# A change to a kernel

A Trainium2 kernel in Tile. Each change is traced through the code before it is run; then its result is given, and at the end why.

## The inputs

From the reference program:

~~~python
kernel_name = 'mk_xattn_ffn_d2_seqx_r4_8e1316'
~~~

The reference program's inputs, by name, type and shape:

~~~text
x: float32 [16, 112, 256]
ctx_1024: float32 [16, 375, 256]
mask_1x1xSxS2_ff0: float32 [1, 1, 112, 375]
mask_BxS_bk1: bool [16, 112]
L0_xattn_wq: float32 [256, 256]
L0_xattn_wk: float32 [256, 256]
L0_xattn_wv: float32 [256, 256]
L0_xattn_wo: float32 [256, 256]
L0_ffn_wr: float32 [8, 256]
L0_ffn_w1: float32 [8, 256, 1024]
L0_ffn_b1: float32 [8, 1024]
L0_ffn_w2: float32 [8, 1024, 256]
L0_ffn_b2: float32 [8, 256]
L1_ffn_gate_w: float32 [256, 8]
L1_ffn_w1: float32 [8, 256, 1024]
L1_ffn_w2: float32 [8, 1024, 256]
L1_ffn_w3: float32 [8, 256, 1024]
~~~

## The kernel

This version passes the check below.

~~~python
from contextlib import ExitStack
import concourse.bass as bass
import concourse.tile as tile
from concourse import mybir
from concourse.masks import make_identity
from concourse._compat import with_exitstack
F32 = mybir.dt.float32
I32 = mybir.dt.int32
U32 = mybir.dt.uint32
U8 = mybir.dt.uint8
AF = mybir.ActivationFunctionType
ALU = mybir.AluOpType
AX = mybir.AxisListType
PSUM = bass.MemoryType.PSUM
DRAM = bass.MemoryType.DRAM
B, S, S2, D = 16, 112, 375, 256
H, HD = 16, 16
E, F = 8, 1024
KC = D // 128
FC = F // 128
NK, KT = 3, 125
T = B * S
TOP_K = 2
CAP = max(8, int(max(1, T * TOP_K // E) * 1.25))
NJ = CAP // S
ROWS = E * CAP
G = 4
EPS = 1e-5
NEG_BIG = 1.0e9
BIG = 3.0e38
JITTER2 = 0.02
assert CAP == NJ * S and S2 == NK * KT
@with_exitstack
def xattn_ffn_kernel(ctx: ExitStack, tc: tile.TileContext, a: dict, out: bass.AP):
    nc = tc.nc
    const = ctx.enter_context(tc.tile_pool(name="const", bufs=1))
    dram = ctx.enter_context(tc.tile_pool(name="dram", bufs=1, space=DRAM))
    wpool = ctx.enter_context(tc.tile_pool(name="wpool", bufs=3))
    small = ctx.enter_context(tc.tile_pool(name="small", bufs=2))
    ident = const.tile([128, 128], F32, name="ident")
    make_identity(nc, ident)
    ones = const.tile([S, S], F32, name="ones")
    nc.gpsimd.memset(ones, 1.0)
    before = const.tile([S, S], F32, name="before")
    nc.gpsimd.affine_select(
        out=before, in_=ones, pattern=[[1, S]], compare_op=ALU.is_gt, fill=0.0, base=0, channel_multiplier=-1
    )
    iota8 = const.tile([S, E], F32, name="iota8")
    nc.gpsimd.iota(iota8, pattern=[[1, E]], base=0, channel_multiplier=0, allow_small_or_imprecise_dtypes=True)
    spare = const.tile([S, 1], F32, name="spare")
    nc.gpsimd.iota(spare, pattern=[[0, 1]], base=ROWS, channel_multiplier=1, allow_small_or_imprecise_dtypes=True)
    eps = const.tile([128, 1], F32, name="eps")
    nc.gpsimd.memset(eps, EPS)
    zeros = const.tile([128, D], F32, name="zeros")
    nc.gpsimd.memset(zeros, 0.0)
    xg = dram.tile([ROWS + S, D], F32, name="xg")
    yg = dram.tile([ROWS + S, D], F32, name="yg")
    x = const.tile([S, B, D], F32, name="x")
    nc.sync.dma_start(out=x, in_=a["x"].rearrange("b s d -> s b d"))
    gates = const.tile([S, B, TOP_K], F32, name="gates")
    dest = const.tile([S, B, TOP_K], I32, name="dest")
    macc = const.tile([S, B + 1, E], F32, name="macc")
    nc.gpsimd.memset(macc[:, 0, :], 0.0)
    bias1 = const.tile([S, B], F32, name="bias1")
    wrT = const.tile([128, KC, E], F32, name="wrT")
    gw = const.tile([128, KC, E], F32, name="gw")
    b1T = const.tile([128, E, FC], F32, name="b1T")
    w_te = const.tile([S, B, E], F32, name="w_te")
    mv4 = const.tile([S, B, 2], F32, name="mv4")
    def w_in(src, e, name):
        t = wpool.tile([128, KC, F], F32, tag="w", name=f"{name}_{e}")
        nc.sync.dma_start(out=t, in_=src[e].rearrange("(k p) f -> p k f", p=128))
        return t
    def w_out(src, e, name, pool=wpool):
        t = pool.tile([128, FC, D], F32, tag="w", name=f"{name}_{e}")
        nc.sync.dma_start(out=t, in_=src[e].rearrange("(k p) d -> p k d", p=128))
        return t
    def stats(mv, j, xt):
        st = small.tile([S, 6], F32, tag="st", name="st")
        nc.vector.bn_stats(out=st, in_=xt)
        nc.vector.bn_aggr(out=mv[:, j, :], in_=st)
    def rstd_of(mv, n):
        r = small.tile([S, n], F32, tag=f"rstd{n}", name="rstd")
        nc.scalar.activation(r, mv[:, :, 1], AF.Sqrt, bias=eps[:S])
        nc.vector.reciprocal(r, r)
        return r
    def normed(pool, mv, rstd, j, xt, tag, bufs=2):
        xn = pool.tile([S, D], F32, tag=tag, name=tag, bufs=bufs)
        nc.vector.tensor_scalar(xn, xt, mv[:, j, 0:1], rstd[:, j : j + 1], ALU.subtract, ALU.mult)
        return xn
    def transposed(psum, tag, dst, src):
        ps = psum.tile([128, KC, S], F32, tag=tag, name="ps_t")
        for k in range(KC):
            nc.tensor.transpose(ps[:, k, :], src[:, k * 128 : (k + 1) * 128], ident[:S, :S])
        nc.scalar.copy(dst, ps)
    def top2(lg):
        srt = small.tile([S, G, 8], F32, tag="srt", name="srt")
        ind = small.tile([S, G, 8], U32, tag="ind", name="ind")
        for j in range(G):
            nc.vector.max(srt[:, j, :], lg[:, j, :])
            nc.vector.max_index(ind[:, j, :], srt[:, j, :], lg[:, j, :])
        num = small.tile([S, G, TOP_K], F32, tag="num", name="num")
        nc.vector.tensor_copy(num, ind[:, :, 0:TOP_K])
        oh = small.tile([S, G, TOP_K, E], F32, tag="oh", name="oh")
        full = [S, G, TOP_K, E]
        nc.vector.tensor_tensor(
            oh,
            iota8.unsqueeze(1).unsqueeze(1).to_broadcast(full),
            num.unsqueeze(3).to_broadcast(full),
            ALU.is_equal,
        )
        return srt, num, oh
    cstack = ExitStack()
    cpool = cstack.enter_context(tc.tile_pool(name="cpool", bufs=1))
    c_nat = [cpool.tile([KT, NK, D], F32, name=f"c_{b}") for b in range(B)]
    c_T = [cpool.tile([128, KC, S2], F32, name=f"cT_{b}") for b in range(B)]
    with tc.tile_pool(name="aw", bufs=1) as aw, tc.tile_pool(name="ap", bufs=2) as ap, tc.tile_pool(
        name="ps_sc", bufs=4, space=PSUM
    ) as ps_sc, tc.tile_pool(name="ps_t", bufs=2, space=PSUM) as ps_t, tc.tile_pool(
        name="ps_a", bufs=1, space=PSUM
    ) as ps_a:
        wq = aw.tile([128, KC, D], F32, name="wq")
        wk = aw.tile([128, KC, D], F32, name="wk")
        wv = aw.tile([128, KC, D], F32, name="wv")
        wo = aw.tile([128, KC, D], F32, name="wo")
        nmask = aw.tile([S, S2], F32, name="nmask")
        mrow = aw.tile([B, S], U8, name="mrow")
        wr_nat = aw.tile([E, D], F32, name="wr_nat")
        b1_nat = aw.tile([E * FC, 128], F32, name="b1_nat")
        def load_c(b):
            nc.sync.dma_start(out=c_nat[b], in_=a["ctx_1024"][b].rearrange("(c p) d -> p c d", p=KT))
        for t, n in ((wq, "wq"), (wk, "wk")):
            nc.scalar.dma_start(out=t, in_=a[f"L0_xattn_{n}"].rearrange("(k p) f -> p k f", p=128))
        load_c(0)
        for t, n in ((wv, "wv"), (wo, "wo")):
            nc.scalar.dma_start(out=t, in_=a[f"L0_xattn_{n}"].rearrange("(k p) f -> p k f", p=128))
        nc.sync.dma_start(out=nmask, in_=a["mask_1x1xSxS2_ff0"][0, 0])
        load_c(1)
        nc.sync.dma_start(out=mrow, in_=a["mask_BxS_bk1"])
        nc.sync.dma_start(out=wr_nat, in_=a["L0_ffn_wr"])
        nc.sync.dma_start(out=gw, in_=a["L1_ffn_gate_w"].rearrange("(k p) e -> p k e", p=128))
        nc.sync.dma_start(out=b1_nat, in_=a["L0_ffn_b1"].rearrange("e (k p) -> (e k) p", p=128))
        for b in range(2, B):
            load_c(b)
        nc.sync.dma_start(
            out=xg[0:ROWS, :].rearrange("(p r) d -> p r d", p=128),
            in_=zeros.unsqueeze(1).to_broadcast([128, ROWS // 128, D]),
        )
        nc.sync.dma_start(out=yg[ROWS : ROWS + S, :], in_=zeros[:S, :])
        w1_next, w2_next = w_in(a["L0_ffn_w1"], 0, "w1"), w_out(a["L0_ffn_w2"], 0, "w2")
        wqp = aw.tile([128, KC, 2, D], F32, name="wqp")
        nc.gpsimd.memset(wqp, 0.0)
        for k in range(KC):
            for p in range(2):
                nc.gpsimd.tensor_copy(
                    wqp[:, k, p, :].rearrange("q (h two d) -> q h two d", two=2, d=HD)[:, :, p, :],
                    wq[:, k, :].rearrange("q (h two d) -> q h two d", two=2, d=HD)[:, :, p, :],
                )
        nc.vector.tensor_scalar(nmask, nmask, -1.0, None, ALU.mult)
        mv1 = aw.tile([S, B, 2], F32, name="mv1")
        for b in range(B):
            stats(mv1, b, x[:, b, :])
        rstd1 = aw.tile([S, B], F32, name="rstd1")
        nc.scalar.activation(rstd1, mv1[:, :, 1], AF.Sqrt, bias=eps[:S])
        nc.vector.reciprocal(rstd1, rstd1)
        mrow_f = aw.tile([B, S], F32, name="mrow_f")
        nc.vector.tensor_copy(mrow_f, mrow)
        psm = ps_t.tile([128, 512], F32, tag="t", name="psm")
        nc.tensor.transpose(psm[:S, :B], mrow_f, ident[:B, :B])
        nc.vector.tensor_scalar(bias1, psm[:S, :B], NEG_BIG, -NEG_BIG, ALU.mult, ALU.add)
        psr = ps_t.tile([128, 512], F32, tag="t", name="psr")
        for k in range(KC):
            nc.tensor.transpose(psr[:, k * E : (k + 1) * E], wr_nat[:, k * 128 : (k + 1) * 128], ident[:E, :E])
        nc.vector.tensor_copy(wrT, psr[:, : KC * E].rearrange("p (k e) -> p k e", e=E))
        psb = ps_t.tile([128, 512], F32, tag="t", name="psb")
        nc.tensor.transpose(psb[:, : E * FC], b1_nat, ident[: E * FC, : E * FC])
        nc.vector.tensor_copy(b1T, psb[:, : E * FC].rearrange("p (e k) -> p e k", k=FC))
        QB = 2
        qTs, kTs, vs, mv2s = {}, {}, {}, {}
        def prep_q(g):
            xnT = ap.tile([128, KC, QB * S], F32, tag="xnT", name="xnT")
            for j in range(QB):
                xn = normed(ap, mv1, rstd1, g * QB + j, x[:, g * QB + j, :], "xn")
                transposed(ps_t, "t", xnT[:, :, j * S : (j + 1) * S], xn)
            qT = ap.tile([128, KC, 2, QB * S], F32, tag="qT", name="qT")
            for c in range(KC):
                for p in range(2):
                    ps = ps_a.tile([128, QB * S], F32, tag="m", name="ps_q")
                    for k in range(KC):
                        nc.tensor.matmul(
                            ps,
                            wqp[:, k, p, c * 128 : (c + 1) * 128],
                            xnT[:, k, :],
                            start=(k == 0),
                            stop=(k == KC - 1),
                        )
                    nc.scalar.mul(qT[:, c, p, :], ps, -1.0 / HD**0.5)
            qTs[g] = qT
        def prep_c(b):
            for k in range(KC):
                ps = ps_t.tile([128, S2], F32, tag="t", name="ps_c")
                for c in range(NK):
                    nc.tensor.transpose(
                        ps[:, c * KT : (c + 1) * KT], c_nat[b][:, c, k * 128 : (k + 1) * 128], ident[:KT, :KT]
                    )
                nc.scalar.copy(c_T[b][:, k, :], ps)
        def prep_kv(b):
            kT = ap.tile([128, KC, S2], F32, tag="kT", name="kT")
            for c in range(KC):
                ps = ps_a.tile([128, S2], F32, tag="m", name="ps_k")
                for k in range(KC):
                    nc.tensor.matmul(
                        ps,
                        wk[:, k, c * 128 : (c + 1) * 128],
                        c_T[b][:, k, :],
                        start=(k == 0),
                        stop=(k == KC - 1),
                    )
                nc.scalar.copy(kT[:, c, :], ps)
            v = ap.tile([KT, NK, D], F32, tag="v", name="v")
            for c in range(NK):
                ps = ps_a.tile([KT, D], F32, tag="m", name="ps_v")
                for k in range(KC):
                    nc.tensor.matmul(
                        ps,
                        c_T[b][:, k, c * KT : (c + 1) * KT],
                        wv[:, k, :],
                        start=(k == 0),
                        stop=(k == KC - 1),
                    )
                nc.vector.tensor_copy(v[:, c, :], ps)
            kTs[b], vs[b] = kT, v
        def scores(b, c, p, nmx, ssum):
            qT, kT = qTs[b // QB], kTs[b]
            q0 = (b % QB) * S
            ps = []
            for i in range(4):
                r = slice(32 * i, 32 * i + 32)
                t = ps_sc.tile([S, S2], F32, tag="sc", name="ps_s")
                nc.tensor.matmul(t, qT[r, c, p, q0 : q0 + S], kT[r, c, :], start=True, stop=True)
                ps.append(t)
            got = []
            for i in range(4):
                h = 8 * c + 2 * i + p
                s = ap.tile([S, S2], F32, tag="s", name="s", bufs=6)
                nc.vector.tensor_tensor_reduce(
                    out=s,
                    in0=ps[i],
                    in1=nmask,
                    scale=1.0,
                    scalar=BIG,
                    op0=ALU.add,
                    op1=ALU.min,
                    accum_out=nmx[:, h : h + 1],
                )
                nc.scalar.activation(
                    s, s, AF.Exp, bias=nmx[:, h : h + 1], scale=-1.0, accum_out=ssum[:, h : h + 1]
                )
                got.append((h, s))
            return got
        def values(b, got, av):
            for n, (h, s) in enumerate(got):
                pt = ps_t.tile([KT, NK, S], F32, tag="t", name="ps_at")
                for c in range(NK):
                    nc.tensor.transpose(pt[:, c, :], s[:, c * KT : (c + 1) * KT], ident[:S, :S])
                aT = ap.tile([KT, NK, S], F32, tag="aT", name="aT", bufs=3)
                if n % 2:
                    nc.scalar.copy(aT, pt)
                else:
                    nc.vector.tensor_copy(aT, pt)
                for c in range(NK):
                    nc.tensor.matmul(
                        av[:, h * HD : (h + 1) * HD],
                        aT[:, c, :],
                        vs[b][:, c, h * HD : (h + 1) * HD],
                        start=(c == 0),
                        stop=(c == NK - 1),
                    )
        def finish_attn(b, av, ssum):
            rs = ap.tile([S, H], F32, tag="rs", name="rs")
            nc.vector.reciprocal(rs, ssum)
            o = ap.tile([S, D], F32, tag="o", name="o")
            nc.vector.tensor_tensor(
                o.rearrange("s (h d) -> s h d", d=HD),
                av.rearrange("s (h d) -> s h d", d=HD),
                rs.unsqueeze(2).to_broadcast([S, H, HD]),
                ALU.mult,
            )
            oT = ap.tile([128, KC, S], F32, tag="oT", name="oT")
            transposed(ps_t, "t", oT, o)
            ps = ps_a.tile([S, D], F32, tag="m", name="ps_o")
            for k in range(KC):
                nc.tensor.matmul(ps, oT[:, k, :], wo[:, k, :], start=(k == 0), stop=(k == KC - 1))
            nc.vector.tensor_tensor(x[:, b, :], ps, x[:, b, :], ALU.add)
            g = b // G
            if b % G == 0:
                mv2s[g] = small.tile([S, G, 2], F32, tag="mv", name="mv2")
            stats(mv2s[g], b % G, x[:, b, :])
            if b % G == G - 1:
                route0(g)
        def route0(g):
            rstd = rstd_of(mv2s[g], G)
            psl = ps_a.tile([S, G, E], F32, tag="m", name="ps_l")
            xns = []
            for j in range(G):
                xn = normed(ap, mv2s[g], rstd, j, x[:, g * G + j, :], "xn2", 6)
                xns.append(xn)
                xT = ap.tile([128, KC, S], F32, tag="oT", name="xT")
                transposed(ps_t, "t", xT, xn)
                for k in range(KC):
                    nc.tensor.matmul(
                        psl[:, j, :], xT[:, k, :], wrT[:, k, :], start=(k == 0), stop=(k == KC - 1)
                    )
            lg = small.tile([S, G, E], F32, tag="lg", name="lg")
            nc.vector.tensor_copy(lg, psl)
            srt, num, oh = top2(lg)
            t0 = g * G
            e2 = small.tile([S, G], F32, tag="e2", name="e2")
            nc.vector.tensor_tensor(e2, srt[:, :, 1], srt[:, :, 0], ALU.subtract)
            nc.scalar.activation(e2, e2, AF.Exp)
            den = small.tile([S, G], F32, tag="den", name="den")
            nc.vector.tensor_scalar(den, e2, 1.0, None, ALU.add)
            nc.vector.reciprocal(gates[:, t0 : t0 + G, 0], den)
            nc.vector.tensor_tensor(gates[:, t0 : t0 + G, 1], e2, gates[:, t0 : t0 + G, 0], ALU.mult)
            m = small.tile([S, G, E], F32, tag="m", name="m")
            nc.vector.tensor_tensor(m, oh[:, :, 0, :], oh[:, :, 1, :], ALU.add)
            for j in range(G):
                nc.vector.tensor_tensor(macc[:, t0 + j + 1, :], macc[:, t0 + j, :], m[:, j, :], ALU.add)
            psp = ps_a.tile([S, G, E], F32, tag="m", name="ps_p")
            nc.tensor.matmul(psp, before, m, start=True, stop=False)
            nc.tensor.matmul(psp, ones, macc[:, t0 : t0 + G, :], start=False, stop=True)
            pr = small.tile([S, G, TOP_K, E], F32, tag="pr", name="pr")
            nc.vector.tensor_tensor(pr, oh, psp.unsqueeze(2).to_broadcast([S, G, TOP_K, E]), ALU.mult)
            pos = small.tile([S, G, TOP_K], F32, tag="pos", name="pos")
            nc.vector.tensor_reduce(pos, pr, AX.X, ALU.add)
            keep = small.tile([S, G, TOP_K], F32, tag="keep", name="keep")
            nc.vector.tensor_scalar(keep, pos, float(CAP), None, ALU.is_lt)
            row = small.tile([S, G, TOP_K], F32, tag="row", name="row")
            nc.vector.scalar_tensor_tensor(row, num, float(CAP), pos, ALU.mult, ALU.add)
            nc.vector.scalar_tensor_tensor(row, row, spare, keep, ALU.subtract, ALU.mult)
            nc.vector.tensor_scalar(dest[:, t0 : t0 + G, :], row, spare, None, ALU.add)
            for j in range(G):
                for k in range(TOP_K):
                    nc.gpsimd.indirect_dma_start(
                        out=xg[:, :],
                        out_offset=bass.IndirectOffsetOnAxis(ap=dest[:, t0 + j, k : k + 1], axis=0),
                        in_=xns[j],
                        in_offset=None,
                    )
        prep_q(0)
        prep_c(0)
        prep_kv(0)
        pending = None
        for b in range(B):
            nmx = ap.tile([S, H], F32, tag="nmx", name="nmx")
            ssum = ap.tile([S, H], F32, tag="ssum", name="ssum")
            av = ps_a.tile([S, D], F32, tag="av", name="av")
            for n in range(4):
                got = scores(b, n // 2, n % 2, nmx, ssum)
                if pending is not None:
                    pb, pgot, pav, psum_, last = pending
                    values(pb, pgot, pav)
                    if last:
                        finish_attn(pb, pav, psum_)
                pending = (b, got, av, ssum, n == 3)
                if b + 1 < B:
                    if n == 0:
                        prep_c(b + 1)
                    if n == 1:
                        prep_kv(b + 1)
                    if n == 2 and (b + 1) % QB == 0:
                        prep_q((b + 1) // QB)
        pb, pgot, pav, psum_, last = pending
        values(pb, pgot, pav)
        finish_attn(pb, pav, psum_)
    HALVES = ((0, 3), (3, 2))
    with tc.tile_pool(name="fp", bufs=2) as fp, tc.tile_pool(name="ps_ft", bufs=2, space=PSUM) as ps_ft, tc.tile_pool(
        name="ps_fh", bufs=3, space=PSUM
    ) as ps_fh, tc.tile_pool(name="ps_fy", bufs=2, space=PSUM) as ps_fy:
        def load_slots(e):
            t = fp.tile([S, NJ, D], F32, tag="xs", name="xs")
            nc.sync.dma_start(
                out=t, in_=xg[e * CAP : (e + 1) * CAP, :].rearrange("(j p) d -> p j d", p=S)
            )
            b2 = fp.tile([S, D], F32, tag="b2", name="b2")
            nc.sync.dma_start(out=b2, in_=a["L0_ffn_b2"][e : e + 1, :].to_broadcast([S, D]))
            return t, b2
        def hidden0(xsT, w1, e, half):
            j0, nj = HALVES[half]
            hT = fp.tile([128, FC, 3 * S], F32, tag="hT", name="hT")
            for f in range(FC):
                ps = ps_fh.tile([128, 3 * S], F32, tag="h", name="ps_h")
                for k in range(KC):
                    nc.tensor.matmul(
                        ps[:, : nj * S],
                        w1[:, k, f * 128 : (f + 1) * 128],
                        xsT[:, k, j0 * S : (j0 + nj) * S],
                        start=(k == 0),
                        stop=(k == KC - 1),
                    )
                nc.scalar.activation(
                    hT[:, f, : nj * S], ps[:, : nj * S], AF.Gelu_apprx_tanh, bias=b1T[:, e, f : f + 1]
                )
            return hT
        def result0(hT, w2, b2, y, half):
            j0, nj = HALVES[half]
            for j in range(nj):
                ps = ps_fy.tile([S, D], F32, tag="y", name="ps_y")
                for f in range(FC):
                    nc.tensor.matmul(
                        ps, hT[:, f, j * S : (j + 1) * S], w2[:, f, :], start=(f == 0), stop=(f == FC - 1)
                    )
                nc.vector.tensor_tensor(y[:, j0 + j, :], ps, b2, ALU.add)
        def store0(e, y):
            nc.sync.dma_start(out=yg[e * CAP : (e + 1) * CAP, :].rearrange("(j p) d -> p j d", p=S), in_=y)
        nxt = load_slots(0)
        pending = None
        for e in range(E):
            (xs, b2), w1, w2 = nxt, w1_next, w2_next
            if e + 1 < E:
                nxt = load_slots(e + 1)
                w1_next, w2_next = w_in(a["L0_ffn_w1"], e + 1, "w1"), w_out(a["L0_ffn_w2"], e + 1, "w2")
            xsT = fp.tile([128, KC, CAP], F32, tag="xsT", name="xsT")
            for j in range(NJ):
                ps = ps_ft.tile([128, KC, S], F32, tag="t", name="ps_t")
                for k in range(KC):
                    nc.tensor.transpose(ps[:, k, :], xs[:, j, k * 128 : (k + 1) * 128], ident[:S, :S])
                nc.vector.tensor_copy(xsT[:, :, j * S : (j + 1) * S], ps)
            y = fp.tile([S, NJ, D], F32, tag="y", name="y")
            for half in range(2):
                hT = hidden0(xsT, w1, e, half)
                if pending is not None:
                    result0(*pending[0])
                    if pending[1] is not None:
                        store0(*pending[1])
                pending = ((hT, w2, b2, y, half), (e, y) if half else None)
        result0(*pending[0])
        store0(*pending[1])
    with tc.tile_pool(name="bp", bufs=2) as bp, tc.tile_pool(name="ps_bs", bufs=2, space=PSUM) as ps_bs, tc.tile_pool(
        name="ps_bt", bufs=3, space=PSUM
    ) as ps_bt, tc.tile_pool(name="ps_bo", bufs=2, space=PSUM) as ps_bo:
        def combine(t):
            for k in range(TOP_K):
                yt = bp.tile([S, D], F32, tag="yt", name="yt", bufs=6)
                nc.gpsimd.indirect_dma_start(
                    out=yt,
                    out_offset=None,
                    in_=yg[:, :],
                    in_offset=bass.IndirectOffsetOnAxis(ap=dest[:, t, k : k + 1], axis=0),
                )
                nc.vector.scalar_tensor_tensor(
                    x[:, t, :], yt, gates[:, t, k : k + 1], x[:, t, :], ALU.mult, ALU.add
                )
        def attend(b, qT):
            ps = ps_bs.tile([S, S2], F32, tag="s", name="ps_s")
            for k in range(KC):
                nc.tensor.matmul(ps, qT[:, k, :], c_T[b][:, k, :], start=(k == 0), stop=(k == KC - 1))
            s = bp.tile([S, S2], F32, tag="s", name="s", bufs=3)
            nc.vector.tensor_scalar(s, ps, 1.0 / D**0.5, bias1[:, b : b + 1], ALU.mult, ALU.add)
            nm = small.tile([S, 1], F32, tag="nm", name="nm")
            nc.vector.tensor_reduce(nm, s, AX.X, ALU.max, negate=True)
            sm = small.tile([S, 1], F32, tag="sm", name="sm")
            nc.scalar.activation(s, s, AF.Exp, bias=nm, accum_out=sm)
            rs = small.tile([S, 1], F32, tag="rs", name="rs")
            nc.vector.reciprocal(rs, sm)
            pt = ps_bt.tile([KT, NK, S], F32, tag="t", name="ps_at")
            for c in range(NK):
                nc.tensor.transpose(pt[:, c, :], s[:, c * KT : (c + 1) * KT], ident[:S, :S])
            aT = bp.tile([KT, NK, S], F32, tag="aT", name="aT")
            nc.vector.tensor_copy(aT, pt)
            po = ps_bo.tile([S, D], F32, tag="o", name="ps_o")
            for c in range(NK):
                nc.tensor.matmul(po, aT[:, c, :], c_nat[b][:, c, :], start=(c == 0), stop=(c == NK - 1))
            nc.vector.scalar_tensor_tensor(x[:, b, :], po, rs, x[:, b, :], ALU.mult, ALU.add)
        for g in range(B // G):
            mv3 = small.tile([S, G, 2], F32, tag="mv", name="mv3")
            for j in range(G):
                combine(g * G + j)
                stats(mv3, j, x[:, g * G + j, :])
            rstd = rstd_of(mv3, G)
            for j in range(G):
                b = g * G + j
                xn = normed(bp, mv3, rstd, j, x[:, b, :], "xn")
                qT = bp.tile([128, KC, S], F32, tag="qT", name="qT")
                transposed(ps_bt, "t", qT, xn)
                attend(b, qT)
                stats(mv4, b, x[:, b, :])
    cstack.close()
    N = G * S
    with tc.tile_pool(name="gp", bufs=2) as gp, tc.tile_pool(
        name="vpool", bufs=2
    ) as vpool, tc.tile_pool(name="ps_gh", bufs=2, space=PSUM) as ps_gh, tc.tile_pool(
        name="ps_gy", bufs=2, space=PSUM
    ) as ps_gy, tc.tile_pool(name="ps_gt", bufs=2, space=PSUM) as ps_gt:
        xT4 = gp.tile([128, KC, T], F32, name="xT4", bufs=1)
        rstd4 = rstd_of(mv4, B)
        def route1(g):
            psl = ps_gy.tile([S, G, E], F32, tag="y", name="ps_l")
            for j in range(G):
                b = g * G + j
                xn = normed(gp, mv4, rstd4, b, x[:, b, :], "xn")
                transposed(ps_gt, "t", xT4[:, :, b * S : (b + 1) * S], xn)
                for k in range(KC):
                    nc.tensor.matmul(
                        psl[:, j, :], xT4[:, k, b * S : (b + 1) * S], gw[:, k, :], start=(k == 0), stop=(k == KC - 1)
                    )
            lg = small.tile([S, G, E], F32, tag="lg", name="lg")
            nc.vector.tensor_copy(lg, psl)
            srt, num, oh = top2(lg)
            full = [S, G, TOP_K, E]
            thr = srt[:, :, 0:TOP_K].unsqueeze(3).to_broadcast(full)
            ab = small.tile([S, G, E], F32, tag="ab", name="ab")
            nc.vector.scalar_tensor_tensor(ab, lg, -1.0, lg, ALU.mult, ALU.max)
            f = small.tile(full, F32, tag="f", name="f")
            nc.vector.tensor_tensor(f, ab.unsqueeze(2).to_broadcast(full), thr, ALU.max)
            d = small.tile(full, F32, tag="d", name="d")
            nc.vector.tensor_tensor(d, thr, lg.unsqueeze(2).to_broadcast(full), ALU.subtract)
            keep = small.tile(full, F32, tag="keep1", name="keep")
            nc.vector.scalar_tensor_tensor(keep, f, JITTER2, d, ALU.mult, ALU.is_ge)
            nc.vector.tensor_tensor(keep[:, :, 1, :], keep[:, :, 1, :], oh[:, :, 0, :], ALU.is_gt)
            nc.vector.tensor_scalar(d, d, 0.0, None, ALU.max)
            nc.scalar.activation(d, d, AF.Exp, scale=-1.0)
            nc.vector.tensor_tensor(d, d, keep, ALU.mult)
            mult = small.tile([S, G, TOP_K], F32, tag="mult", name="mult")
            nc.vector.tensor_reduce(mult, d, AX.X, ALU.add)
            nc.vector.reciprocal(mult, mult)
            nc.vector.tensor_tensor(f, oh, mult.unsqueeze(3).to_broadcast(full), ALU.mult)
            nc.vector.tensor_tensor(w_te[:, g * G : (g + 1) * G, :], f[:, :, 0, :], f[:, :, 1, :], ALU.add)
        def hidden1(w1, w3, g):
            hT = gp.tile([128, FC, N], F32, tag="hT", name="hT")
            cols = slice(g * N, (g + 1) * N)
            for f in range(FC):
                p1 = ps_gh.tile([128, N], F32, tag="h1", name="ps_h1")
                p3 = ps_gh.tile([128, N], F32, tag="h3", name="ps_h3")
                for w, ps in ((w1, p1), (w3, p3)):
                    for k in range(KC):
                        nc.tensor.matmul(
                            ps,
                            w[:, k, f * 128 : (f + 1) * 128],
                            xT4[:, k, cols],
                            start=(k == 0),
                            stop=(k == KC - 1),
                        )
                si = gp.tile([128, N], F32, tag="si", name="si")
                nc.scalar.activation(si, p1, AF.Silu)
                nc.vector.tensor_tensor(hT[:, f, :], p3, si, ALU.mult)
            return hT
        def result1(hT, w2, e, g):
            for j in range(G):
                t = g * G + j
                ps = ps_gy.tile([S, D], F32, tag="y", name="ps_y")
                for f in range(FC):
                    nc.tensor.matmul(
                        ps, hT[:, f, j * S : (j + 1) * S], w2[:, f, :], start=(f == 0), stop=(f == FC - 1)
                    )
                nc.vector.scalar_tensor_tensor(
                    x[:, t, :], ps, w_te[:, t, e : e + 1], x[:, t, :], ALU.mult, ALU.add
                )
                if e == E - 1:
                    nc.sync.dma_start(out=out[t], in_=x[:, t, :])
        pending = None
        for e in range(E):
            w1, w3 = w_in(a["L1_ffn_w1"], e, "v1"), w_in(a["L1_ffn_w3"], e, "v3")
            w2 = w_out(a["L1_ffn_w2"], e, "v2", vpool)
            for g in range(B // G):
                if e == 0:
                    route1(g)
                hT = hidden1(w1, w3, g)
                if pending is not None:
                    result1(*pending)
                pending = (hT, w2, e, g)
        result1(*pending)
_INS = [
    "x", "ctx_1024", "mask_1x1xSxS2_ff0", "mask_BxS_bk1", "L0_xattn_wq", "L0_xattn_wk", "L0_xattn_wv", "L0_xattn_wo",
    "L0_ffn_wr", "L0_ffn_w1", "L0_ffn_b1", "L0_ffn_w2", "L0_ffn_b2", "L1_ffn_gate_w", "L1_ffn_w1", "L1_ffn_w2",
    "L1_ffn_w3",
]
_OUT = (B, S, D)
def kernel(**inputs):
    import numpy as np
    import concourse.bacc as bacc
    from concourse.bass_utils import run_bass_kernel_spmd
    nc = bacc.Bacc("TRN2", target_bir_lowering=False, num_devices=1)
    arrays, aps = {}, {}
    for name in _INS:
        arr = np.ascontiguousarray(inputs[name])
        arrays[f"in_{name}"] = arr
        aps[name] = nc.dram_tensor(f"in_{name}", arr.shape, mybir.dt.from_np(arr.dtype), kind="ExternalInput").ap()
    out = nc.dram_tensor("out_0", _OUT, F32, kind="ExternalOutput").ap()
    with tile.TileContext(nc) as tc:
        xattn_ffn_kernel(tc, aps, out)
    r = run_bass_kernel_spmd(nc, [arrays], core_ids=[0])
    return r.results[0]["out_0"]
~~~

## The check

Each version is built for the chip and then run in the instruction-level simulator with its race detector on. The run must end, and the outputs must be finite and agree with the reference within bounds. A version can fail by a data race, a semaphore race, a deadlock, NaN or inf, wrong values, a read of memory that it has not written, or a refusal by the build. The simulator fills memory that was never written with NaN and refuses most reads of bytes that still belong to an earlier tile. Tile gives a tile its slot at its first write; tiles of one tag take their slots in the order in which the code first writes them, while other ready work may be reordered; a deadlock over slots is found when the kernel is built.

## Change 1, to the kernel above

~~~diff
--- before.py
+++ after.py
@@ -24,12 +24,15 @@
 CAP = max(8, int(max(1, T * TOP_K // E) * 1.25))
 NJ = CAP // S
 ROWS = E * CAP
+FULL = T
+CAP1 = 640
+ST = 128
 G = 4
 EPS = 1e-5
 NEG_BIG = 1.0e9
 BIG = 3.0e38
 JITTER2 = 0.02
-assert CAP == NJ * S and S2 == NK * KT
+assert CAP == NJ * S and S2 == NK * KT and CAP1 == 5 * ST and (FULL - CAP1) % (3 * ST) == 0
 @with_exitstack
 def xattn_ffn_kernel(ctx: ExitStack, tc: tile.TileContext, a: dict, out: bass.AP):
     nc = tc.nc
@@ -55,6 +58,8 @@
     nc.gpsimd.memset(zeros, 0.0)
     xg = dram.tile([ROWS + S, D], F32, name="xg")
     yg = dram.tile([ROWS + S, D], F32, name="yg")
+    xg1 = dram.tile([E * FULL, D], F32, name="xg1")
+    yg1 = dram.tile([E * FULL, D], F32, name="yg1")
     x = const.tile([S, B, D], F32, name="x")
     nc.sync.dma_start(out=x, in_=a["x"].rearrange("b s d -> s b d"))
     gates = const.tile([S, B, TOP_K], F32, name="gates")
@@ -65,8 +70,11 @@
     wrT = const.tile([128, KC, E], F32, name="wrT")
     gw = const.tile([128, KC, E], F32, name="gw")
     b1T = const.tile([128, E, FC], F32, name="b1T")
-    w_te = const.tile([S, B, E], F32, name="w_te")
-    mv4 = const.tile([S, B, 2], F32, name="mv4")
+    mults = const.tile([S, B, TOP_K], F32, name="mults")
+    dest1 = const.tile([S, B, TOP_K], I32, name="dest1")
+    macc1 = const.tile([S, B + 1, E], F32, name="macc1")
+    nc.gpsimd.memset(macc1[:, 0, :], 0.0)
+    most = const.tile([1, 1], I32, name="most")
     def w_in(src, e, name):
         t = wpool.tile([128, KC, F], F32, tag="w", name=f"{name}_{e}")
         nc.sync.dma_start(out=t, in_=src[e].rearrange("(k p) f -> p k f", p=128))
@@ -110,6 +118,19 @@
             ALU.is_equal,
         )
         return srt, num, oh
+    def places(psum, tag, acc, t0, oh):
+        m = small.tile([S, G, E], F32, tag="m", name="m")
+        nc.vector.tensor_tensor(m, oh[:, :, 0, :], oh[:, :, 1, :], ALU.add)
+        for j in range(G):
+            nc.vector.tensor_tensor(acc[:, t0 + j + 1, :], acc[:, t0 + j, :], m[:, j, :], ALU.add)
+        psp = psum.tile([S, G, E], F32, tag=tag, name="ps_p")
+        nc.tensor.matmul(psp, before, m, start=True, stop=False)
+        nc.tensor.matmul(psp, ones, acc[:, t0 : t0 + G, :], start=False, stop=True)
+        pr = small.tile([S, G, TOP_K, E], F32, tag="pr", name="pr")
+        nc.vector.tensor_tensor(pr, oh, psp.unsqueeze(2).to_broadcast([S, G, TOP_K, E]), ALU.mult)
+        pos = small.tile([S, G, TOP_K], F32, tag="pos", name="pos")
+        nc.vector.tensor_reduce(pos, pr, AX.X, ALU.add)
+        return pos
     cstack = ExitStack()
     cpool = cstack.enter_context(tc.tile_pool(name="cpool", bufs=1))
     c_nat = [cpool.tile([KT, NK, D], F32, name=f"c_{b}") for b in range(B)]
@@ -148,6 +169,12 @@
         )
         nc.sync.dma_start(out=yg[ROWS : ROWS + S, :], in_=zeros[:S, :])
         w1_next, w2_next = w_in(a["L0_ffn_w1"], 0, "w1"), w_out(a["L0_ffn_w2"], 0, "w2")
+        for slots in (xg1, yg1):
+            for e in range(E):
+                nc.sync.dma_start(
+                    out=slots[e * FULL : (e + 1) * FULL, :].rearrange("(p r) d -> p r d", p=128),
+                    in_=zeros.unsqueeze(1).to_broadcast([128, FULL // 128, D]),
+                )
         wqp = aw.tile([128, KC, 2, D], F32, name="wqp")
         nc.gpsimd.memset(wqp, 0.0)
         for k in range(KC):
@@ -322,17 +349,7 @@
             nc.vector.tensor_scalar(den, e2, 1.0, None, ALU.add)
             nc.vector.reciprocal(gates[:, t0 : t0 + G, 0], den)
             nc.vector.tensor_tensor(gates[:, t0 : t0 + G, 1], e2, gates[:, t0 : t0 + G, 0], ALU.mult)
-            m = small.tile([S, G, E], F32, tag="m", name="m")
-            nc.vector.tensor_tensor(m, oh[:, :, 0, :], oh[:, :, 1, :], ALU.add)
-            for j in range(G):
-                nc.vector.tensor_tensor(macc[:, t0 + j + 1, :], macc[:, t0 + j, :], m[:, j, :], ALU.add)
-            psp = ps_a.tile([S, G, E], F32, tag="m", name="ps_p")
-            nc.tensor.matmul(psp, before, m, start=True, stop=False)
-            nc.tensor.matmul(psp, ones, macc[:, t0 : t0 + G, :], start=False, stop=True)
-            pr = small.tile([S, G, TOP_K, E], F32, tag="pr", name="pr")
-            nc.vector.tensor_tensor(pr, oh, psp.unsqueeze(2).to_broadcast([S, G, TOP_K, E]), ALU.mult)
-            pos = small.tile([S, G, TOP_K], F32, tag="pos", name="pos")
-            nc.vector.tensor_reduce(pos, pr, AX.X, ALU.add)
+            pos = places(ps_a, "m", macc, t0, oh)
             keep = small.tile([S, G, TOP_K], F32, tag="keep", name="keep")
             nc.vector.tensor_scalar(keep, pos, float(CAP), None, ALU.is_lt)
             row = small.tile([S, G, TOP_K], F32, tag="row", name="row")
@@ -438,7 +455,9 @@
         store0(*pending[1])
     with tc.tile_pool(name="bp", bufs=2) as bp, tc.tile_pool(name="ps_bs", bufs=2, space=PSUM) as ps_bs, tc.tile_pool(
         name="ps_bt", bufs=3, space=PSUM
-    ) as ps_bt, tc.tile_pool(name="ps_bo", bufs=2, space=PSUM) as ps_bo:
+    ) as ps_bt, tc.tile_pool(name="ps_bo", bufs=2, space=PSUM) as ps_bo, tc.tile_pool(
+        name="ps_bl", bufs=1, space=PSUM
+    ) as ps_bl:
         def combine(t):
             for k in range(TOP_K):
                 yt = bp.tile([S, D], F32, tag="yt", name="yt", bufs=6)
@@ -451,6 +470,51 @@
                 nc.vector.scalar_tensor_tensor(
                     x[:, t, :], yt, gates[:, t, k : k + 1], x[:, t, :], ALU.mult, ALU.add
                 )
+        def route1(g):
+            rstd = rstd_of(mv4s[g], G)
+            psl = ps_bl.tile([S, G, E], F32, tag="l", name="ps_l")
+            xns = []
+            for j in range(G):
+                b = g * G + j
+                xn = normed(bp, mv4s[g], rstd, j, x[:, b, :], "xn2", 6)
+                xns.append(xn)
+                xT = bp.tile([128, KC, S], F32, tag="xT", name="xT")
+                transposed(ps_bt, "t", xT, xn)
+                for k in range(KC):
+                    nc.tensor.matmul(
+                        psl[:, j, :], xT[:, k, :], gw[:, k, :], start=(k == 0), stop=(k == KC - 1)
+                    )
+            lg = small.tile([S, G, E], F32, tag="lg", name="lg")
+            nc.vector.tensor_copy(lg, psl)
+            srt, num, oh = top2(lg)
+            full = [S, G, TOP_K, E]
+            thr = srt[:, :, 0:TOP_K].unsqueeze(3).to_broadcast(full)
+            ab = small.tile([S, G, E], F32, tag="ab", name="ab")
+            nc.vector.scalar_tensor_tensor(ab, lg, -1.0, lg, ALU.mult, ALU.max)
+            f = small.tile(full, F32, tag="f", name="f")
+            nc.vector.tensor_tensor(f, ab.unsqueeze(2).to_broadcast(full), thr, ALU.max)
+            d = small.tile(full, F32, tag="d", name="d")
+            nc.vector.tensor_tensor(d, thr, lg.unsqueeze(2).to_broadcast(full), ALU.subtract)
+            keep = small.tile(full, F32, tag="keep1", name="keep")
+            nc.vector.scalar_tensor_tensor(keep, f, JITTER2, d, ALU.mult, ALU.is_ge)
+            nc.vector.tensor_tensor(keep[:, :, 1, :], keep[:, :, 1, :], oh[:, :, 0, :], ALU.is_gt)
+            nc.vector.tensor_scalar(d, d, 0.0, None, ALU.max)
+            nc.scalar.activation(d, d, AF.Exp, scale=-1.0)
+            nc.vector.tensor_tensor(d, d, keep, ALU.mult)
+            t0 = g * G
+            mult = mults[:, t0 : t0 + G, :]
+            nc.vector.tensor_reduce(mult, d, AX.X, ALU.add)
+            nc.vector.reciprocal(mult, mult)
+            pos = places(ps_bl, "l", macc1, t0, oh)
+            nc.vector.scalar_tensor_tensor(dest1[:, t0 : t0 + G, :], num, float(FULL), pos, ALU.mult, ALU.add)
+            for j in range(G):
+                for k in range(TOP_K):
+                    scatter = nc.gpsimd.indirect_dma_start(
+                        out=xg1[:, :],
+                        out_offset=bass.IndirectOffsetOnAxis(ap=dest1[:, t0 + j, k : k + 1], axis=0),
+                        in_=xns[j],
+                        in_offset=None,
+                    )
         def attend(b, qT):
             ps = ps_bs.tile([S, S2], F32, tag="s", name="ps_s")
             for k in range(KC):
@@ -472,7 +536,9 @@
             for c in range(NK):
                 nc.tensor.matmul(po, aT[:, c, :], c_nat[b][:, c, :], start=(c == 0), stop=(c == NK - 1))
             nc.vector.scalar_tensor_tensor(x[:, b, :], po, rs, x[:, b, :], ALU.mult, ALU.add)
+        mv4s = {}
         for g in range(B // G):
+            mv4s[g] = bp.tile([S, G, 2], F32, tag="mv4", name="mv4")
             mv3 = small.tile([S, G, 2], F32, tag="mv", name="mv3")
             for j in range(G):
                 combine(g * G + j)
@@ -484,92 +550,99 @@
                 qT = bp.tile([128, KC, S], F32, tag="qT", name="qT")
                 transposed(ps_bt, "t", qT, xn)
                 attend(b, qT)
-                stats(mv4, b, x[:, b, :])
+                stats(mv4s[g], j, x[:, b, :])
+            route1(g)
+        pst = ps_bl.tile([S, G, E], F32, tag="l", name="ps_n")
+        nc.tensor.matmul(pst[:, 0, :], ones, macc1[:, B, :], start=True, stop=True)
+        nc.vector.tensor_reduce(most, pst[0:1, 0, :], AX.X, ALU.max)
     cstack.close()
-    N = G * S
     with tc.tile_pool(name="gp", bufs=2) as gp, tc.tile_pool(
         name="vpool", bufs=2
     ) as vpool, tc.tile_pool(name="ps_gh", bufs=2, space=PSUM) as ps_gh, tc.tile_pool(
         name="ps_gy", bufs=2, space=PSUM
     ) as ps_gy, tc.tile_pool(name="ps_gt", bufs=2, space=PSUM) as ps_gt:
-        xT4 = gp.tile([128, KC, T], F32, name="xT4", bufs=1)
-        rstd4 = rstd_of(mv4, B)
-        def route1(g):
-            psl = ps_gy.tile([S, G, E], F32, tag="y", name="ps_l")
-            for j in range(G):
-                b = g * G + j
-                xn = normed(gp, mv4, rstd4, b, x[:, b, :], "xn")
-                transposed(ps_gt, "t", xT4[:, :, b * S : (b + 1) * S], xn)
+        MAXT = 3
+        def slots1(e, r0, nt):
+            xs = gp.tile([ST, CAP1 // ST, D], F32, tag="xs", name="xs")
+            row = e * FULL + r0
+            nc.sync.dma_start(
+                out=xs[:, :nt, :], in_=xg1[row : row + nt * ST, :].rearrange("(j p) d -> p j d", p=ST)
+            )
+            xT = gp.tile([128, KC, CAP1], F32, tag="xT", name="xT")
+            for j in range(nt):
+                ps = ps_gt.tile([128, KC, ST], F32, tag="t", name="ps_t")
                 for k in range(KC):
-                    nc.tensor.matmul(
-                        psl[:, j, :], xT4[:, k, b * S : (b + 1) * S], gw[:, k, :], start=(k == 0), stop=(k == KC - 1)
-                    )
-            lg = small.tile([S, G, E], F32, tag="lg", name="lg")
-            nc.vector.tensor_copy(lg, psl)
-            srt, num, oh = top2(lg)
-            full = [S, G, TOP_K, E]
-            thr = srt[:, :, 0:TOP_K].unsqueeze(3).to_broadcast(full)
-            ab = small.tile([S, G, E], F32, tag="ab", name="ab")
-            nc.vector.scalar_tensor_tensor(ab, lg, -1.0, lg, ALU.mult, ALU.max)
-            f = small.tile(full, F32, tag="f", name="f")
-            nc.vector.tensor_tensor(f, ab.unsqueeze(2).to_broadcast(full), thr, ALU.max)
-            d = small.tile(full, F32, tag="d", name="d")
-            nc.vector.tensor_tensor(d, thr, lg.unsqueeze(2).to_broadcast(full), ALU.subtract)
-            keep = small.tile(full, F32, tag="keep1", name="keep")
-            nc.vector.scalar_tensor_tensor(keep, f, JITTER2, d, ALU.mult, ALU.is_ge)
-            nc.vector.tensor_tensor(keep[:, :, 1, :], keep[:, :, 1, :], oh[:, :, 0, :], ALU.is_gt)
-            nc.vector.tensor_scalar(d, d, 0.0, None, ALU.max)
-            nc.scalar.activation(d, d, AF.Exp, scale=-1.0)
-            nc.vector.tensor_tensor(d, d, keep, ALU.mult)
-            mult = small.tile([S, G, TOP_K], F32, tag="mult", name="mult")
-            nc.vector.tensor_reduce(mult, d, AX.X, ALU.add)
-            nc.vector.reciprocal(mult, mult)
-            nc.vector.tensor_tensor(f, oh, mult.unsqueeze(3).to_broadcast(full), ALU.mult)
-            nc.vector.tensor_tensor(w_te[:, g * G : (g + 1) * G, :], f[:, :, 0, :], f[:, :, 1, :], ALU.add)
-        def hidden1(w1, w3, g):
-            hT = gp.tile([128, FC, N], F32, tag="hT", name="hT")
-            cols = slice(g * N, (g + 1) * N)
+                    nc.tensor.transpose(ps[:, k, :], xs[:, j, k * 128 : (k + 1) * 128], ident)
+                nc.vector.tensor_copy(xT[:, :, j * ST : (j + 1) * ST], ps)
+            return xT
+        def hidden1(w1, w3, xT, j0, nt):
+            n = nt * ST
+            hT = gp.tile([128, FC, MAXT * ST], F32, tag="hT", name="hT")
             for f in range(FC):
-                p1 = ps_gh.tile([128, N], F32, tag="h1", name="ps_h1")
-                p3 = ps_gh.tile([128, N], F32, tag="h3", name="ps_h3")
+                p1 = ps_gh.tile([128, MAXT * ST], F32, tag="h1", name="ps_h1")
+                p3 = ps_gh.tile([128, MAXT * ST], F32, tag="h3", name="ps_h3")
                 for w, ps in ((w1, p1), (w3, p3)):
                     for k in range(KC):
                         nc.tensor.matmul(
-                            ps,
+                            ps[:, :n],
                             w[:, k, f * 128 : (f + 1) * 128],
-                            xT4[:, k, cols],
+                            xT[:, k, j0 * ST : j0 * ST + n],
                             start=(k == 0),
                             stop=(k == KC - 1),
                         )
-                si = gp.tile([128, N], F32, tag="si", name="si")
-                nc.scalar.activation(si, p1, AF.Silu)
-                nc.vector.tensor_tensor(hT[:, f, :], p3, si, ALU.mult)
+                si = gp.tile([128, MAXT * ST], F32, tag="si", name="si")
+                nc.scalar.activation(si[:, :n], p1[:, :n], AF.Silu)
+                nc.vector.tensor_tensor(hT[:, f, :n], p3[:, :n], si[:, :n], ALU.mult)
             return hT
-        def result1(hT, w2, e, g):
-            for j in range(G):
-                t = g * G + j
-                ps = ps_gy.tile([S, D], F32, tag="y", name="ps_y")
+        def result1(hT, w2, row, nt):
+            y = gp.tile([ST, MAXT, D], F32, tag="y", name="y")
+            for j in range(nt):
+                ps = ps_gy.tile([ST, D], F32, tag="y", name="ps_y")
                 for f in range(FC):
                     nc.tensor.matmul(
-                        ps, hT[:, f, j * S : (j + 1) * S], w2[:, f, :], start=(f == 0), stop=(f == FC - 1)
-                    )
-                nc.vector.scalar_tensor_tensor(
-                    x[:, t, :], ps, w_te[:, t, e : e + 1], x[:, t, :], ALU.mult, ALU.add
-                )
-                if e == E - 1:
-                    nc.sync.dma_start(out=out[t], in_=x[:, t, :])
+                        ps, hT[:, f, j * ST : (j + 1) * ST], w2[:, f, :], start=(f == 0), stop=(f == FC - 1)
+                    )
+                nc.vector.tensor_copy(y[:, j, :], ps)
+            nc.sync.dma_start(
+                out=yg1[row : row + nt * ST, :].rearrange("(j p) d -> p j d", p=ST), in_=y[:, :nt, :]
+            )
+        def weights1(e):
+            w1, w3 = w_in(a["L1_ffn_w1"], e, "v1"), w_in(a["L1_ffn_w3"], e, "v3")
+            return w1, w3, w_out(a["L1_ffn_w2"], e, "v2", vpool)
         pending = None
+        xT = slots1(0, 0, CAP1 // ST)
         for e in range(E):
-            w1, w3 = w_in(a["L1_ffn_w1"], e, "v1"), w_in(a["L1_ffn_w3"], e, "v3")
-            w2 = w_out(a["L1_ffn_w2"], e, "v2", vpool)
-            for g in range(B // G):
-                if e == 0:
-                    route1(g)
-                hT = hidden1(w1, w3, g)
+            w1, w3, w2 = weights1(e)
+            xT_next = None
+            for j0, nt in ((0, 3), (3, 2)):
+                hT = hidden1(w1, w3, xT, j0, nt)
+                if j0 == 0 and e + 1 < E:
+                    xT_next = slots1(e + 1, 0, CAP1 // ST)
                 if pending is not None:
                     result1(*pending)
-                pending = (hT, w2, e, g)
+                pending = (hT, w2, e * FULL + j0 * ST, nt)
+            xT = xT_next
         result1(*pending)
+        n_most = nc.values_load(most[0:1, 0:1], min_val=0, max_val=T)
+        with tc.If(n_most > CAP1):
+            for e in range(E):
+                w1, w3, w2 = weights1(e)
+                for r0 in range(CAP1, FULL, MAXT * ST):
+                    hT = hidden1(w1, w3, slots1(e, r0, MAXT), 0, MAXT)
+                    result1(hT, w2, e * FULL + r0, MAXT)
+        for t in range(B):
+            for k in range(TOP_K):
+                yt = gp.tile([S, D], F32, tag="yt", name="yt", bufs=8)
+                nc.gpsimd.indirect_dma_start(
+                    out=yt,
+                    out_offset=None,
+                    in_=yg1[:, :],
+                    in_offset=bass.IndirectOffsetOnAxis(ap=dest1[:, t, k : k + 1], axis=0),
+                )
+                nc.vector.scalar_tensor_tensor(
+                    x[:, t, :], yt, mults[:, t, k : k + 1], x[:, t, :], ALU.mult, ALU.add
+                )
+            nc.sync.dma_start(out=out[t], in_=x[:, t, :])
 _INS = [
     "x", "ctx_1024", "mask_1x1xSxS2_ff0", "mask_BxS_bk1", "L0_xattn_wq", "L0_xattn_wk", "L0_xattn_wv", "L0_xattn_wo",
     "L0_ffn_wr", "L0_ffn_w1", "L0_ffn_b1", "L0_ffn_w2", "L0_ffn_b2", "L1_ffn_gate_w", "L1_ffn_w1", "L1_ffn_w2",
~~~

### Trace

1. Hunks in order.
- Constants: FULL=1792, CAP1=640, ST=128, and a longer assert.
- DRAM tiles xg1 and yg1, each [14336, 256].
- Const pool: w_te and mv4 leave; mults, dest1, macc1, most enter.
- `places()` is factored out of route0.
- 16 zero-fill DMAs on sync for xg1 and yg1.
- route0 calls `places(ps_a, "m", macc, t0, oh)`.
- New PSUM pool ps_bl (1 buffer, tag "l").
- route1 moves into the bp phase, with tags xn2 (6), xT, mv4 in bp and an indirect scatter to xg1.
- Expert totals are reduced to `most`.
- Last phase: slots1, hidden1, result1, weights1, a `tc.If`, and a gather that combines.

2. Constants. T=16*112=1792 and CAP=int(448*1.25)=560=5*112. CAP1=5*128, and 1792-640=1152=3*384, so the assert holds. `range(640, 1792, 384)` gives 640, 1024, 1408, ending at 1792 exactly. No row is left out or doubled.

3. SBUF. The attention phase is the tightest, so it is summed in bytes with 32-byte padding.
- Old const: 20160 of kept tiles + w_te 512 + mv4 128 = 20800. New const: 20160 + mults 128 + dest1 128 + macc1 544 + most 32 = 20992.
- small, over all its tags: old 4800. The tags mult (2*32) and rstd16 (2*64) vanish, giving 4608.
- cpool: 16*(3072+3008)=97280. wpool: 24576. aw: 16096.
- ap: 2048+3584+7168+6016+6144+9024+4032+128+2048+1792+6144+256=48384.
- Old total 211936; new total 20992+4608+97280+24576+16096+48384=211936.

The Trainium skill (SBUF) gives about 208 KiB usable, leaving about 900. The net growth is zero. The bp pool reaches about 25 KB beside 147 KB. The last phase has gp 62464 + vpool 16384 without cpool. Space closes.

4. PSUM. bp phase: ps_bs 2 + ps_bt 3 + ps_bo 2 + ps_bl 1 = 8 banks. Last phase: h1 2 + h3 2 + y 2 + t 2 = 8. Widths: h1 is 384*4=1536 bytes and ps_t is 2*128*4=1024, each inside one bank. Exactly full, not over.

5. Could the single "l" slot deadlock? In route1, psl is first written, then read last by `nc.vector.tensor_copy(lg, psl)`; only later does `places` write psp, whose last reader is `pr`. The next group's psl comes after that, and pst comes after the fourth psp. No instruction needs two "l" tiles at once. In psl the j groups are opened and closed in turn over disjoint columns, so a later `start` clears bits of a finished sum only. By the Trainium skill (PSUM), clearing bits leaves data alone.

6. places. `before[p,s]` is 1 for s>p, so the first matmul counts earlier rows in the same batch. `ones` with `acc[:, t0 : t0 + G, :]` adds all earlier batches. For t0=0 it reads macc1 rows 0..3: row 0 is memset, rows 1..3 are written by the loop just above. For g=3 it reads rows 12..15, and row 16 is written for the total. route0 gets the same statements with macc and ps_a, so it is unaltered.

7. Scatter rows. dest1 = num*1792 + pos, with pos at most 1791, so at most 7*1792+1791=14335 < 14336. These integers are exact in fp32 before the I32 write. Within an expert each token has its own pos, and the two choices of a token have different experts, so indices do not repeat within a DMA. Here the whole `num*FULL+pos` space is used, and no spare row is needed.

8. Zero-fill against scatter: does anything order them? Both name the DRAM tile xg1, and each scatter names `xg1[:, :]`, so the write-after-write is recorded on the tile, and slots1's read waits for the scatters. The fill uses [128,14,256] over 1792 rows, 128*14=1792, and covers all 8 experts of both tensors. Every row later read has bytes.

9. route1 sources. `mv4s[g]` is first written by `stats(mv4s[g], j, ...)`, j=0..3, then read by rstd_of, which needs [S,4]. Two slots suffice as g's tile ends in route1(g). xn2 has 6 slots for 4 live tiles plus two; those of g+1 wait for g's scatters, which depend on nothing later. xT in bp has its own tag. x[:, b] is final for attention by then and is not changed until the last gather. gw is loaded in the first phase.

10. Weight values. Old: `f = oh*mult`, summed over k into w_te, so token output is x + sum over k of mult_k*y(expert k). New: mults[t,k] multiplies the row gathered by dest1[t,k]. Reduction and reciprocal run on the slice `mults[:, t0 : t0 + G, :]`, shape [S,4,2], the same as before. The algebra agrees; every token of an expert is kept, as the dense version did.

11. most. `ones` with macc1[:, 16, :] gives totals in every row of pst[:, 0, :]; the reduce reads pst[0:1,0,:], just written, and writes one I32. VectorE may read PSUM, and the output is in SBUF with a 4-byte dtype. The op is MAX, so no sum accumulates in an integer. Whether the builder objects to an I32 reduce output is not printed; max of exact integers gives no ground for it.

12. slots1 layout. xs puts slot row j*128+p at [p,j]; the transposes put it in column j*128+p of xT. hidden1 with j0=3, nt=2 reads columns 384..639; result1 stores at row e*1792+384 with "(j p)". Slot order is kept. `ident` is 128x128, matching 128-row inputs. Only `[:, :n]` of p1, p3, si and hT is written and only that part is read: with nt=2, n=256 and j reaches 1.

13. Slots in the last phase. xT has 2: current, and next written after the first half; the e+2 tile is needed only after e's second half. hT: a new half needs the slot of two halves before, whose result1 was emitted already. w2: at the top of e+1, live ones are e (pending) plus the new, so two. w has 3 for v1 and v3, as the slots of e-1 free after its last hidden1. No cycle.

14. The If. If a count is at most 640, all pos are at most 639 and the first pass has computed them. If more, the body covers rows 640..1791 of every expert. `result1(*pending)` precedes it, so no tile is held for later; tiles made inside end inside. Weights are reloaded under the same tags. `n_most` comes from `most`, bounded by T=1792, a legal limit since one expert gets a token at most once. The condition form is the documented comparison on a runtime value.

15. Final gather. It names `yg1[:, :]`, thus follows all result1 stores, inside and outside the If. yt is [112,256] with 8 slots. dest1 and mults are const tiles that outlive bp. The store of out[t] follows both updates of x[:, t, :]. The variable `scatter` is assigned but unused, which is harmless.

16. Weighing. No fault was found. The riskiest new access is the runtime branch over yg1 with the later gather; the whole-tensor `in_=yg1[:, :]` plus zero-filled rows closes it. Remaining doubt lies with the I32 reduce and values_load, whose builder checks are unseen. The forecast is a pass.

Verdict before the run: it passes the check (chance of passing: 82 in 100).

### Result

The version passed the check. It also gave the right result on a Trainium2 chip.

## Why change 1 passed

A near version produced NaN or inf:

~~~text
NonfiniteError: xg1_85 has 4864 nan elements, 2.96875%
~~~

From that version to this one:

~~~diff
--- before.py
+++ after.py
@@ -170,4 +170,10 @@
         nc.sync.dma_start(out=yg[ROWS : ROWS + S, :], in_=zeros[:S, :])
         w1_next, w2_next = w_in(a["L0_ffn_w1"], 0, "w1"), w_out(a["L0_ffn_w2"], 0, "w2")
+        for slots in (xg1, yg1):
+            for e in range(E):
+                nc.sync.dma_start(
+                    out=slots[e * FULL : (e + 1) * FULL, :].rearrange("(p r) d -> p r d", p=128),
+                    in_=zeros.unsqueeze(1).to_broadcast([128, FULL // 128, D]),
+                )
         wqp = aw.tile([128, KC, 2, D], F32, name="wqp")
         nc.gpsimd.memset(wqp, 0.0)
~~~

The easiest break is the first read of `xg1`. `slots1(e, 0, CAP1 // ST)` loads 640 rows of an expert, however many tokens that expert received. The scatters write only rows `num*FULL + pos`, in all 16*112*2 = 3584 of 14336 rows, so an expert with fewer than 640 tokens leaves rows in the loaded block that no scatter reaches.

The line that keeps this right is the zero fill, `out=slots[e * FULL : (e + 1) * FULL, :]`. It covers 128*14 = 1792 rows for each of 8 experts. It is written before the scatters to the same DRAM tile, so Tile's dependency tracking orders the two writes.

The near version lacks exactly this loop. Its message counts 4864 NaN elements as 2.96875%, so the block read has 163840 elements = 640*256. That is one `slots1` load, and 4864/256 = 19 whole rows were never written, so 621 were. The message does not name the expert or the reading instruction; that it is the load in `slots1` is likely, from the size.

The deciding rule comes from the check's own statement that never-written memory holds NaN, and from the message. The loop also fills `yg1`; whether that half is needed alone was not run.

The trace in hindsight. The forecast was right. Step 8 decided it: the fill covers all 8 experts of both tensors, so "Every row later read has bytes". The near version's 19 unwritten rows confirm the risk that step closes. The space total of 211936 bytes, the 8 + 8 PSUM banks and the top row 14335 all recount. The last step put the runtime branch first and named the zero-filled rows only as part of its closing line; the near run shows the fill is the line that mattered. The pass settles the open doubts of steps 11 and 16, that the builder accepts the I32 reduce output and `values_load`. It does not show whether the `tc.If` body was entered: no printed count does.

To carry over. When dense work becomes fixed-capacity slots filled by a scatter, compare the rows each load reads with the rows the scatter surely writes, and find the earlier write that covers the difference.
